# A change to a kernel

A Trainium2 kernel in raw Bass. Each change is traced through the code before it is run; then its result is given, and at the end why.

## The inputs

From the reference program:

~~~python
kernel_name = 'mk_prb_d1_jaxref_r2_76ea37'
_drawn_inputs = setup_inputs
def setup_inputs(seed: int=0):
    np.random.seed(seed)
    _w = jnp.asarray
    def _L0_attn_setup():
        import jax, jax.numpy as jnp
        import numpy as np
        HEADS = 8
        KS = 4
        ST = 2
        key = jax.random.key(seed)
        k1, k2, k3, k4 = jax.random.split(key, 4)
        B, L, C = (8, 1024, 512)
        s = C ** (-0.5)
        x = jax.random.normal(k1, (B, L, C), dtype=jnp.float32)
        w_qkv = jax.random.normal(k2, (C, 3 * C), dtype=jnp.float32) * s
        w_out = jax.random.normal(k3, (C, C), dtype=jnp.float32) * s
        b_out = jax.random.normal(k4, (C,), dtype=jnp.float32)
        return {'x': x, 'w_qkv': w_qkv, 'w_out': w_out, 'b_out': b_out}
    _L0_attn_in = _L0_attn_setup()
    def _L0_ffn_setup():
        import jax, jax.numpy as jnp
        import numpy as np
        BLOCK = 16
        _GRID = jnp.array([0.0, 0.5, 1.0, 1.5, 2.0, 3.0, 4.0, 6.0], dtype=jnp.float32)
        _MID = jnp.array([0.25, 0.75, 1.25, 1.75, 2.5, 3.5, 5.0], dtype=jnp.float32)
        def fp4_quant_dequant(x):
            shape = x.shape
            xb = x.reshape(shape[:-1] + (shape[-1] // BLOCK, BLOCK))
            scale = jnp.max(jnp.abs(xb), axis=-1, keepdims=True) / 6.0
            scale = jnp.maximum(scale, jnp.float32(1e-12))
            xn = xb / scale
            idx = jnp.searchsorted(_MID, jnp.abs(xn))
            q = _GRID[idx] * jnp.sign(xn) * scale
            return q.reshape(shape)
        def fp4_linear(x, w):
            xq = fp4_quant_dequant(x)
            wq = fp4_quant_dequant(w)
            return jnp.einsum('bsk,nk->bsn', xq, wq)
        key = jax.random.key(seed)
        k1, k2, k3, k4 = jax.random.split(key, 4)
        H, I = (512, 1408)
        x = jax.random.normal(k1, (4, 2048, H), dtype=jnp.float32)
        w_gate = jax.random.normal(k2, (I, H), dtype=jnp.float32) * 0.02
        w_up = jax.random.normal(k3, (I, H), dtype=jnp.float32) * 0.02
        w_down = jax.random.normal(k4, (H, I), dtype=jnp.float32) * 0.02
        return {'x': x, 'w_gate': w_gate, 'w_up': w_up, 'w_down': w_down}
    _L0_ffn_in = _L0_ffn_setup()
    _d = {'L0_attn_x': _L0_attn_in['x'], 'L0_attn_w_qkv': _L0_attn_in['w_qkv'], 'L0_attn_w_out': _L0_attn_in['w_out'], 'L0_attn_b_out': _L0_attn_in['b_out'], 'L0_ffn_w_gate': _L0_ffn_in['w_gate'], 'L0_ffn_w_up': _L0_ffn_in['w_up'], 'L0_ffn_w_down': _L0_ffn_in['w_down']}
    _x0 = _d['L0_attn_x']
    _d['L0_attn_x'] = jax.random.normal(jax.random.fold_in(jax.random.key(seed), 1), (8, 1024, 512), dtype=_x0.dtype)
    del _x0
    return _d
def setup_inputs(seed=0):
    import zlib
    import numpy as np
    out = dict(_drawn_inputs(seed))
    spreads = {}
    factors = {}
    for name, (base, spread) in spreads.items():
        noise = np.random.default_rng([zlib.crc32(name.encode()), seed]).standard_normal(out[name].shape)
        drawn = base * np.exp(spread * noise) if base else spread * noise
        out[name] = jnp.asarray(drawn.astype(out[name].dtype))
    for name, factor in factors.items():
        out[name] = (out[name] * factor).astype(out[name].dtype)
    return out
~~~

## The kernel

This version passes the check below. Parts that the changes do not touch are left out, as marked.

~~~python
from contextlib import ExitStack
from typing import NamedTuple
import numpy as np
import concourse.bass as bass
from concourse import mybir
ALU = mybir.AluOpType
ACT = mybir.ActivationFunctionType
F32 = mybir.dt.float32
F16 = mybir.dt.float16
I32 = mybir.dt.int32
AX = mybir.AxisListType
P = 128
B, L, C = 8, 1024, 512
HEADS = 8
DH = C // HEADS
FF = 1408
KC = C // P
FC = FF // P
TPB = L // P
NT = B * TPB
QB = 16
XB = C // QB
HB = FF // QB
BLK = 32
WIN = 4
NWIN = L // BLK + 1
ATT = TPB + 1
EDGE = TPB
EPS = 1e-5
NEG = -1e30
XN_GAIN = 2.0 ** 10
W_TOP = 2.0 ** 13
QKV_GAIN = 2.0 ** -19
SCALE_TOP = 2.0 ** 12
NUDGE = 1.0 + 2.0 ** -22
ROUND = 2.0 ** 22
ROUND_Y = ROUND * (1.0 - 2.0 ** -20)
ROUND_MIN = ROUND * 1.25
STAGES = ("maxima", "scales", "nudged", "inverse", "top", "power", "unit", "gained", "gains", "scaled", "rounder",
          "lifted", "rounded", "valued", "high", "low")
TURNS = [(0, 8), (8, 8), (16, 2 * FC - 16)]
PARTS = [(0, 1024), (1024, FF - 1024)]
CHUNKS = [(0, 512), (512, 512), (1024, FF - 1024)]
def constants():
    t = np.arange(P) % BLK
    s = np.arange(BLK)
    pt, ps = t[:, None] // 2, s[None, :] // 2
    first = np.where((ps == pt - 1) | (ps == pt), 0.0, NEG)
    second = np.where((ps == pt) | (ps == pt + 1), 0.0, NEG)
    edge = np.where(t[:, None] // WIN == s[None, :] // WIN, 0.0, NEG)
    masks = np.stack([np.stack([first, second], 1), np.stack([edge, edge], 1)], 1)
    valid = np.ones((P, 2, 2, HEADS))
    valid[:, 0, 0] = (t >= 2)[:, None]
    valid[:, 0, 1] = (t < BLK - 2)[:, None]
    valid[:, 1, 1] = 0.0
    valid[:WIN, 1, 0] = 0.0
    count = np.full((P, 3), 2.0)
    count[:2, 0] = 1.0
    count[P - 2:, 2] = 1.0
    small = np.concatenate([masks.reshape(P, -1), valid.reshape(P, -1), count], 1).astype(np.float32)
    return small, np.eye(P, dtype=np.float16)
LOOP = B - 2
PER = 6
UNITS = 3 * FC
NSMALL = 2 * 2 * BLK + 2 * 2 * HEADS + 3
def hold(engine, passed):
    engine.sem_inc(passed, 1)
def at(b, per_batch, k):
    return (b + 1) * per_batch + (k + 1)
def follow(steps, do, b, looped=False):
    for step in steps.split():
        c = b + step.count("+") - step.count("'")
        if (looped or "*" not in step) and (not isinstance(c, int) or 0 <= c < B):
            do[step[0]](c, int(step[1:].strip("+'*")))
def batches(engine, first, second, do):
    follow(first, do, -1)
    follow(second, do, -1)
# ... lines 78 to 85 left out
def since(engine, sem, count):
    if not isinstance(count, int) or count > 0:
        engine.wait_ge(sem, count)
class Rows(NamedTuple):
# ... lines 90 to 98 left out
    x_out: object
    def scales_of(self, k):
        return [self.scales[:, k, n, :] for n in range(4)]
def blocks(ap):
    return ap.rearrange("p (n q) -> p n q", q=QB)
def spread(ap):
    return ap.unsqueeze(2).to_broadcast([P, ap.shape[1], QB])
def scale(pool, q, v, s, i):
    since(pool, q["inverse"], i + 1)
    pool.tensor_tensor(blocks(v), blocks(v), spread(s[2]), ALU.mult).then_inc(q["scaled"], 1)
def value(pool, q, v, s, i, count=None):
    since(pool, q["rounded"], i + 1 if count is None else count)
    pool.tensor_tensor(blocks(v), blocks(v), spread(s[3]), ALU.mult).then_inc(q["valued"], 1)
def low(pool, q, v, h, i):
    since(pool, q["high"], i + 1)
    pool.tensor_tensor(h[:, 1], v, h[:, 0], ALU.subtract).then_inc(q["low"], 1)
def block_scales(dve, q, v, s, least, i):
    dve.tensor_reduce(s[0], blocks(v), AX.X, ALU.max, apply_absolute_value=True).then_inc(q["maxima"], 1)
    since(dve, q["maxima"], i + 1)
    dve.tensor_scalar(s[1], s[0], 1.0 / 6.0, least, ALU.mult, ALU.max).then_inc(q["scales"], 1)
    since(dve, q["scales"], i + 1)
    dve.tensor_scalar(s[2], s[1], NUDGE, None, ALU.mult).then_inc(q["nudged"], 1)
    since(dve, q["nudged"], i + 1)
    dve.reciprocal(s[2], s[2]).then_inc(q["inverse"], 1)
def row_gain(dve, q, s, g, gain, i):
    dve.tensor_reduce(g[:, 0:1], s[1], AX.X, ALU.max).then_inc(q["top"], 1)
    since(dve, q["top"], i + 1)
    dve.tensor_scalar(g[:, 1:2].bitcast(I32), g[:, 0:1].bitcast(I32), 0x7F800000, None,
                      ALU.bitwise_and).then_inc(q["power"], 1)
    since(dve, q["power"], i + 1)
    dve.reciprocal(g[:, 2:3], g[:, 1:2]).then_inc(q["unit"], 1)
    dve.tensor_tensor(g[:, 3:4], g[:, 1:2], gain, ALU.mult).then_inc(q["gains"], 1)
    since(dve, q["unit"], i + 1)
    dve.tensor_scalar(s[3], s[1], g[:, 2:3], -SCALE_TOP, ALU.mult, ALU.mult).then_inc(q["gained"], 1)
def rounded(dve, q, v, m, i):
    since(dve, q["rounder"], i + 1)
    dve.scalar_tensor_tensor(v, m, ROUND_MIN, v, ALU.max, ALU.add).then_inc(q["lifted"], 1)
    since(dve, q["lifted"], i + 1)
    dve.scalar_tensor_tensor(v, m, ROUND_MIN, v, ALU.max, ALU.subtract).then_inc(q["rounded"], 1)
def rounder(act, q, v, m, i):
    since(act, q["scaled"], i + 1)
    act.activation(m, v, ACT.Abs, scale=ROUND_Y).then_inc(q["rounder"], 1)
def high(act, q, v, h, i):
    since(act, q["valued"], i + 1)
    act.activation(h[:, 0], v, ACT.Copy).then_inc(q["high"], 1)
def attention(nc, x, w_qkv, w_out, b_out, w_gate, w_up, w_down, small, ident, part, normed, ready, late, idn, wsc,
              raw, rows):
    NQKV = 3 * C
    with ExitStack() as ctx:
        def sb(name, shape, dt=F32):
            return ctx.enter_context(nc.sbuf_tensor(name, shape, dt))
        def sem(name):
            return ctx.enter_context(nc.semaphore(name))
# ... lines 152 to 155 left out
        xt = space[:, ends[1]:ends[2]].rearrange("p (a k n) -> p a k n", a=2, k=KC)
# ... lines 157 to 168 left out
        xh = sb("xh", [P, 4, 2, C], F16)
# ... lines 170 to 188 left out
        acc = [ctx.enter_context(nc.psum_tensor(f"acc{i}", [P, 512], F32)) for i in range(2)]
        trp = ctx.enter_context(nc.psum_tensor("trp", [P, 2, KC, P], F16))
        wtr = ctx.enter_context(nc.psum_tensor("wtr", [P, 2, 4, P], F16))
        prj = ctx.enter_context(nc.psum_tensor("prj", [P, 512], F32))
        sps = ctx.enter_context(nc.psum_tensor("sps", [P, 2, 512], F32))
        ops = ctx.enter_context(nc.psum_tensor("ops", [P, KC, P], F32))
        w_in, o_in, c_in, b_in = [sem(f"w_in{k}") for k in range(KC)], sem("o_in"), sem("c_in"), sem("b_in")
        w_max, w_all, setup, w_hi, w_ready = sem("w_max"), sem("w_all"), sem("setup"), sem("w_hi"), sem("w_ready")
        e_zero, ve_zero, half_set, bias_set, gains = (sem("e_zero"), sem("ve_zero"), sem("half_set"),
                                                      sem("bias_set"), sem("gains"))
        wq_max = sem("wq_max")
        x_in = [sem(f"x_in{i}") for i in range(TPB)]
# ... lines 201 to 210 left out
        proj_done, biased, final = sem("proj_done"), sem("biased"), sem("final")
        pt_zero = sem("pt_zero")
        held = [sem(f"held_{e}") for e in ("dve", "pe", "pool", "sp")]
        stored = [sem(f"stored{i}") for i in range(4)]
        r_in = [sem(f"r_in{i}") for i in range(4)]
        kept = [sem(f"kept{i}") for i in range(4)]
        x_t = x.rearrange("b (i p) c -> (b i) p c", p=P)
        part_t = part.rearrange("(t p) c -> t p c", p=P)
# ... lines 219 to 227 left out
        def unit(b, j):
            return b + (FC - LOOP if j >= 3 else 0)
# ... lines 230 to 232 left out
        QKV = 2 * 8 + TPB
# ... lines 234 to 242 left out
        def q_use(n):
            return 12 * (n // 8) + n % 8
        def v_use(i):
            return 12 * (i // 4) + 8 + i % 4
# ... lines 247 to 277 left out
            def store(b, i):
                sp.wait_ge(final, at(b, TPB, i))
                hold(sp, held[3])
                sp.dma_start(part_t[b * TPB + i], res[:, i % 4, :]).then_inc(stored[i % 4], 16)
# ... lines 282 to 416 left out
        def _(dve):
# ... lines 418 to 517 left out
            def finish(b, i):
                dve.wait_ge(proj_done, at(b, TPB, i))
                dve.wait_ge(biased, at(b, TPB, i))
                dve.scalar_tensor_tensor(res[:, i % 4, :], prj[:, :], sc[:, 5:6], res[:, i % 4, :],
                                         ALU.mult, ALU.add).then_inc(final, 1)
            def normalize(b, i):
                dve.wait_ge(ln_done, at(b, 2, i // 4))
                dve.wait_ge(xlo_done, at(b, TPB, i - 4))
                dve.wait_ge(kept[i % 4], 16 * at(b, 2, i // 4 - 1))
                dve.tensor_scalar(xn[:, i % 4, :], xb[:, i, :], mv[:, i, 0:1], ln[:, i, 2:3],
                                  ALU.subtract, ALU.mult).then_inc(xn_done, 1)
            def unit_scales(b, j):
                m = bs[:, j % 2]
                dve.wait_ge(f_in[j % 3], 16 * at(b, 2, j // 3))
                dve.wait_ge(f["valued"], at(b, PER, j - 2))
                dve.tensor_reduce(m[:, 0], raw[:, j % 3, :].rearrange("p (n q) -> p n q", q=QB), AX.X, ALU.max,
                                  apply_absolute_value=True).then_inc(f["maxima"], 1)
                dve.wait_ge(f["maxima"], at(b, PER, j))
                dve.tensor_scalar(m[:, 1], m[:, 0], 1.0 / 6.0, 1e-12, ALU.mult, ALU.max).then_inc(f["scales"], 1)
                dve.wait_ge(f["scales"], at(b, PER, j))
                dve.tensor_scalar(m[:, 2], m[:, 1], NUDGE, None, ALU.mult).then_inc(f["nudged"], 1)
                dve.tensor_scalar(m[:, 3], m[:, 1], wsc[:, 6:7] if j % 3 < 2 else wsc[:, 7:8], -SCALE_TOP,
                                  ALU.mult, ALU.mult).then_inc(f["gained"], 1)
                dve.wait_ge(f["nudged"], at(b, PER, j))
                dve.reciprocal(m[:, 2], m[:, 2]).then_inc(f["inverse"], 1)
            def round_unit(b, j):
                v = raw[:, j % 3, :]
                dve.wait_ge(f["rounder"], at(b, PER, j))
                dve.scalar_tensor_tensor(v, wm, ROUND_MIN, v, ALU.max, ALU.add).then_inc(f["lifted"], 1)
                dve.wait_ge(f["lifted"], at(b, PER, j))
                dve.scalar_tensor_tensor(v, wm, ROUND_MIN, v, ALU.max, ALU.subtract).then_inc(f["rounded"], 1)
            def low_unit(b, j):
                dve.wait_ge(f["high"], at(b, PER, j))
                dve.tensor_tensor(wh[:, 1], raw[:, j % 3, :], wh[:, 0], ALU.subtract).then_inc(f["low"], 1)
            def first_scales(b, k):
                if isinstance(b, int) and b == B - 1:
                    dve.wait_ge(rows.x_in[k], 16)
                    block_scales(dve, rows.q, rows.raw[:, k, :], rows.scales_of(k), 1e-12 * XN_GAIN, k)
                    row_gain(dve, rows.q, rows.scales_of(k), rows.gains[:, k, :], wsc[:, 4:5], k)
            def first_rounded(b, k):
                if isinstance(b, int) and b == B - 1:
                    rounded(dve, rows.q, rows.raw[:, k, :], rows.rounder, k)
# ... lines 560 to 566 left out
            def unit_gains(b, n):
                if isinstance(b, int) and b == 0:
                    dve.wait_ge(m_done, 9)
                    dve.tensor_reduce(wsc[:, 0:1], tops[:, 0:6], AX.X, ALU.max).then_inc(m_top, 1)
                    dve.tensor_reduce(wsc[:, 1:2], tops[:, 6:9], AX.X, ALU.max).then_inc(m_top, 1)
                    dve.wait_ge(m_all, 2)
                    dve.tensor_scalar(wsc[:, 0:2], wsc[:, 2:4], 1.0 / 6.0, 1e-12, ALU.mult, ALU.max).then_inc(m_step, 1)
                    dve.wait_ge(m_step, 1)
                    dve.tensor_scalar(wsc[:, 2:4].bitcast(I32), wsc[:, 0:2].bitcast(I32), 0x7F800000, None,
                                      ALU.bitwise_and).then_inc(m_step, 1)
                    dve.wait_ge(m_step, 2)
                    dve.reciprocal(wsc[:, 6:8], wsc[:, 2:4]).then_inc(m_step, 1)
                    dve.tensor_scalar(wsc[:, 4:5], wsc[:, 2:3], SCALE_TOP ** -2 / XN_GAIN, None,
                                      ALU.mult).then_inc(m_step, 1)
                    dve.tensor_scalar(wsc[:, 5:6], wsc[:, 3:4], SCALE_TOP ** -2, None, ALU.mult).then_inc(m_step, 1)
                    dve.wait_ge(m_step, 5)
            batches(dve,
# ... lines 584 to 674 left out
        def _(pe):
# ... lines 676 to 738 left out
            def project_out(b, i):
                pe.wait_ge(o_lo, at(b, TPB, i))
                pe.wait_ge(final, at(b, TPB, i - 1))
                three_products(prj[:, :], [((oh[:, i % 4, 0, k], oh[:, i % 4, 1, k]),
                                                   (wo[:, 0, k], wo[:, 1, k])) for k in range(KC)]).then_inc(proj_done, 1)
            def turn_unit(b, j):
                pe.wait_ge(f["low"], at(b, PER, j))
                pe.wait_ge(f["out"], at(b, PER, j - 1))
                for a in range(2):
# ... lines 748 to 750 left out
            def turn_first(b, k):
                if isinstance(b, int) and b == B - 1:
                    pe.wait_ge(rows.q["low"], k + 1)
                    if k == 1:
                        pe.wait_ge(rows.x_out, 1)
                    for a in range(2):
                        for n in range(4):
                            last = pe.transpose(wtr[:, a, n, :], wh[:, a, n * P:(n + 1) * P], idn[:, :])
                    last.then_inc(rows.x_turned, 1)
            def weights_ready(b, n):
                if isinstance(b, int) and b == 0:
# ... lines 762 to 772 left out
def feed_forward(nc, normed, part, late, idn, wsc, rows, out):
    with ExitStack() as ctx:
        def sb(name, shape, dt=F32):
            return ctx.enter_context(nc.sbuf_tensor(name, shape, dt))
        def sem(name):
            return ctx.enter_context(nc.semaphore(name))
        xr, xm, xs, xg, xh, xt = rows.raw, rows.rounder, rows.scales, rows.gains, rows.split, rows.turned
        sg = sb("sg", [P, 2, 512])
        hv = sb("hv", [P, 2, FF])
        hm = sb("hm", [P, FF])
        hs = sb("hs", [P, 4, HB])
        hg = sb("hg", [P, 2, 4])
        hh = sb("hh", [P, 2, FF], F16)
        ht = sb("ht", [P, 2 * FC, P], F16)
        pr = sb("pr", [P, 2, C])
        fo = sb("fo", [P, 2, C])
        acc = [ctx.enter_context(nc.psum_tensor(f"gu{i}", [P, 512], F32)) for i in range(4)]
        trp = [ctx.enter_context(nc.psum_tensor(f"tr{i}", [P, 8, P], F16)) for i in range(2)]
        dps = [ctx.enter_context(nc.psum_tensor(f"dn{i}", [P, 512], F32)) for i in range(2)]
        xq, x_in, x_turned, x_out = rows.q, rows.x_in, rows.x_turned, rows.x_out
        p_in = [sem("p_in0"), sem("p_in1")]
        hq = {n: sem(f"h_{n}") for n in STAGES}
        h_turned, h_out = sem("h_turned"), sem("h_out")
        gu_done, silu_done, h_done = sem("gu_done"), sem("silu_done"), sem("h_done")
        down_done, final = sem("down_done"), sem("ffn_final")
        stored = [sem("fstored0"), sem("fstored1")]
        x_t = normed.rearrange("(t p) c -> t p c", p=P)
        part_t = part.rearrange("(t p) c -> t p c", p=P)
        out_t = out.rearrange("b (i p) c -> (b i) p c", p=P)
        block = ctx.enter_context(nc.Block())
        def steps(engine, step):
            for k in range(2):
                step(0, k)
            with engine.Fori(1, NT // 2 - 1) as pair:
                for k in range(2):
                    step(pair * 2, k)
            for k in range(2):
                step(NT - 2, k)
        def early(i):
            return not isinstance(i, int) or i < NT - 2
        held = [sem(f"fheld_{e}") for e in ("dve", "pe", "pool", "sp")]
        @block.sync
        def _(sp):
            for k in range(2):
                sp.dma_start(pr[:, k, :], part_t[k]).then_inc(p_in[k], 16)
            def store(i, k):
                since(sp, final, i + (k + 1))
                hold(sp, held[3])
                sp.dma_start(out_t[i + k], fo[:, k, :]).then_inc(stored[k], 16)
                if early(i):
                    sp.dma_start(pr[:, k, :], part_t[2:][i + k]).then_inc(p_in[k], 16)
            def step(i, k):
                if early(i):
                    since(sp, xq["low"], i + k + 1)
                    hold(sp, held[3])
                    sp.dma_start(xr[:, k, :], x_t[2:][i + k]).then_inc(x_in[k], 16)
                if k == 1:
                    store(i, 0)
                elif not isinstance(i, int) or i > 0:
                    store(i - 2, 1)
            steps(sp, step)
            store(NT - 2, 1)
            for q in stored:
                sp.wait_ge(q, 16 * NT // 2)
        @block.gpsimd
        def _(pool):
            def scale_hidden(t, k, n):
                lo, size = PARTS[n]
                scale(pool, hq, hv[:, k, lo:lo + size], [hs[:, m, lo // QB:(lo + size) // QB] for m in range(4)], t * 2 + n)
            hsc = [hs[:, n, :] for n in range(4)]
            scale_hidden(0, 0, 0)
            def step(i, k):
                t = i + k
                scale_hidden(t, k, 1)
                value(pool, hq, hv[:, k, :], hsc, t, t * 2 + 2)
                if early(i):
                    scale(pool, xq, xr[:, k, :], rows.scales_of(k), t + 2)
                low(pool, hq, hv[:, k, :], hh, t)
                if early(i):
                    value(pool, xq, xr[:, k, :], rows.scales_of(k), t + 2)
                    low(pool, xq, xr[:, k, :], xh, t + 2)
                if not (isinstance(i, int) and t == NT - 1):
                    scale_hidden(t + 1, 1 - k, 0)
            steps(pool, step)
        @block.vector
        def _(dve):
            hsc = [hs[:, n, :] for n in range(4)]
            def x_scales(i, k):
                since(dve, x_in[k], i * 8 + 16)
                block_scales(dve, xq, xr[:, k, :], rows.scales_of(k), 1e-12 * XN_GAIN, i + k)
                row_gain(dve, xq, rows.scales_of(k), xg[:, k, :], wsc[:, 4:5], i + k)
            def hidden_scales(t, k, n):
                lo, size = PARTS[n]
                since(dve, h_done, t * 3 + 2 + n)
                block_scales(dve, hq, hv[:, k, lo:lo + size], [hs[:, m, lo // QB:(lo + size) // QB] for m in range(4)],
                             1e-12, t * 2 + n)
            def hidden_rounded(t, k, n):
                lo, size = PARTS[n]
                rounded(dve, hq, hv[:, k, lo:lo + size], hm[:, lo:lo + size], t * 2 + n)
            def hidden(t, k, f):
                lo, n = CHUNKS[f]
                u = (3 * k + f) % 2
                since(dve, silu_done, t * 3 + (f + 1))
                dve.scalar_tensor_tensor(hv[:, k, lo:lo + n], acc[2 * u + 1][:, 0:n], xg[:, k, 3:4], sg[:, u, 0:n],
                                         ALU.mult, ALU.mult).then_inc(h_done, 1)
            def finish(i, k):
                since(dve, down_done, i + (k + 1))
                since(dve, p_in[k], i * 8 + 16)
                since(dve, stored[k], i * 8)
                dve.scalar_tensor_tensor(fo[:, k, :], dps[k][:, :], hg[:, k, 3:4], pr[:, k, :],
                                         ALU.mult, ALU.add).then_inc(final, 1)
            hidden(0, 0, 0)
            hidden(0, 0, 1)
            hidden_scales(0, 0, 0)
            hidden(0, 0, 2)
            def step(i, k):
                t = i + k
                last = isinstance(i, int) and t == NT - 1
                hidden_scales(t, k, 1)
                row_gain(dve, hq, hsc, hg[:, k, :], wsc[:, 5:6], t)
                hidden_rounded(t, k, 0)
                hidden_rounded(t, k, 1)
                if early(i):
                    x_scales(i + 2, k)
                if k == 1:
                    finish(i, 0)
                elif not isinstance(i, int) or i > 0:
                    finish(i - 2, 1)
                if early(i):
                    rounded(dve, xq, xr[:, k, :], xm[:, :], t + 2)
                if not last:
                    hidden(t + 1, 1 - k, 0)
                    hidden(t + 1, 1 - k, 1)
                    hidden_scales(t + 1, 1 - k, 0)
                    hidden(t + 1, 1 - k, 2)
            steps(dve, step)
            finish(NT - 2, 1)
        @block.scalar
        def _(act):
            def round_hidden(t, k, n):
                lo, size = PARTS[n]
                rounder(act, hq, hv[:, k, lo:lo + size], hm[:, lo:lo + size], t * 2 + n)
            def silu(i, k, f):
                n = CHUNKS[f][1]
                u = (3 * k + f) % 2
                since(act, gu_done, i * 3 + (f + 1))
                act.activation(sg[:, u, 0:n], acc[2 * u][:, 0:n], ACT.Silu, scale=xg[:, k, 3:4]).then_inc(silu_done, 1)
            def x_out_(i, k):
                since(act, x_turned, i + 1)
                act.activation(xt[:, k].rearrange("p a b c -> p (a b) c"), trp[0][:, :, :], ACT.Copy).then_inc(x_out, 1)
            def h_out_(i, n):
                lo, m = TURNS[n]
                since(act, h_turned, i * 3 + (n + 1))
                act.activation(ht[:, lo:lo + m, :], trp[(1 + n) % 2][:, 0:m, :], ACT.Copy).then_inc(h_out, 1)
            for f in range(3):
                silu(0, 0, f)
            round_hidden(0, 0, 0)
            def step(i, k):
                t = i + k
                round_hidden(t, k, 1)
                high(act, hq, hv[:, k, :], hh, t)
                if early(i):
                    rounder(act, xq, xr[:, k, :], xm[:, :], t + 2)
                last = isinstance(i, int) and t == NT - 1
                if not last:
                    silu(t + 1, 1 - k, 0)
                if early(i):
                    high(act, xq, xr[:, k, :], xh, t + 2)
                if not last:
                    silu(t + 1, 1 - k, 1)
                h_out_(t, 0)
                if not last:
                    silu(t + 1, 1 - k, 2)
                h_out_(t, 1)
                h_out_(t, 2)
                if not last:
                    round_hidden(t + 1, 1 - k, 0)
                if early(i):
                    x_out_(t + 2, k)
            steps(act, step)
        @block.tensor
        def _(pe):
            def turn_x(i, k):
                since(pe, xq["low"], i + 1)
                for a in range(2):
                    for c in range(KC):
                        last = pe.transpose(trp[0][:, a * KC + c, :], xh[:, a, c * P:(c + 1) * P], idn[:, :])
                last.then_inc(x_turned, 1)
            def turn_h(i, n):
                lo, m = TURNS[n]
                since(pe, hq["low"], i + 1)
                if n == 1:
                    since(pe, x_out, i + 2 if not (isinstance(i, int) and i > NT - 2) else NT)
                if n == 2:
                    since(pe, h_out, i * 3 + 1)
                for t in range(lo, lo + m):
                    a, c = divmod(t, FC)
                    last = pe.transpose(trp[(1 + n) % 2][:, t - lo, :], hh[:, a, c * P:(c + 1) * P], idn[:, :])
                last.then_inc(h_turned, 1)
            def gate_up(t, k, f):
                since(pe, x_out, t + 1)
                lo, n = CHUNKS[f]
                u = (3 * k + f) % 2
                since(pe, h_done, t * 3 + (f - 1))
                g, w = (acc[m][:, 0:n].rearrange("p (r j) -> p r j", j=P) for m in (2 * u, 2 * u + 1))
                for c in range(KC):
                    x_hi, x_lo = xt[:, k, 0, c], xt[:, k, 1, c]
                    g_hi, g_lo = (late[:, lo // P:(lo + n) // P, a, c, :] for a in range(2))
                    u_hi, u_lo = (late[:, FC + lo // P:FC + (lo + n) // P, a, c, :] for a in range(2))
                    pe.matmul(g, x_hi, g_hi, start=(c == 0), stop=False)
                    pe.matmul(g, x_hi, g_lo, start=False, stop=False)
                    pe.matmul(w, x_hi, u_hi, start=(c == 0), stop=False)
                    pe.matmul(w, x_hi, u_lo, start=False, stop=False)
                    pe.matmul(g, x_lo, g_hi, start=False, stop=(c == KC - 1))
                    last = pe.matmul(w, x_lo, u_hi, start=False, stop=(c == KC - 1))
                last.then_inc(gu_done, 1)
            def down(t, k, between):
                since(pe, final, t - 1)
                for n, (lo, m) in enumerate(TURNS):
                    since(pe, h_out, t * 3 + n + 1)
                    if n == 2:
                        between()
                    for at in range(lo, lo + m):
                        a, c = divmod(at, FC)
                        last = pe.matmul(dps[k][:, :], ht[:, at], late[:, 2 * FC + c, 0].rearrange("p n j -> p (n j)"), start=(at == 0), stop=(at == 2 * FC - 1))
                        if a == 0:
                            pe.matmul(dps[k][:, :], ht[:, at], late[:, 2 * FC + c, 1].rearrange("p n j -> p (n j)"), start=False, stop=False)
                last.then_inc(down_done, 1)
            for f in range(3):
                gate_up(0, 0, f)
            def step(i, k):
                t = i + k
                last = isinstance(i, int) and t == NT - 1
                if not last:
                    gate_up(t + 1, 1 - k, 0)
                    gate_up(t + 1, 1 - k, 1)
                turn_h(t, 0)
                if not last:
                    gate_up(t + 1, 1 - k, 2)
                turn_h(t, 1)
                turn_h(t, 2)
                down(t, k, lambda: turn_x(t + 2, k) if early(i) else None)
            steps(pe, step)
def build(nc, x, w_qkv, w_out, b_out, w_gate, w_up, w_down, small, ident, out):
    part = nc.dram_tensor("attended", (B * L, C), F32).ap()
    normed = nc.dram_tensor("normed", (B * L, C), F32).ap()
    ready = nc.dram_tensor("ready", (UNITS, P, 2, 4, P), F16).ap()
    with (nc.sbuf_tensor("late", [P, UNITS, 2, 4, P], F16) as late, nc.sbuf_tensor("idn", [P, P], F16) as idn,
          nc.sbuf_tensor("wsc", [P, 8], F32) as wsc, nc.sbuf_tensor("raw", [P, 3, C], F32) as raw,
          nc.sbuf_tensor("scales", [P, 2, 4, XB], F32) as scales, nc.sbuf_tensor("row_gains", [P, 2, 4], F32) as gains,
          nc.sbuf_tensor("split", [P, 2, C], F16) as split, nc.sbuf_tensor("turned", [P, 2, 2, 4, P], F16) as turned,
          ExitStack() as ctx):
        def sem(name):
            return ctx.enter_context(nc.semaphore(name))
        rows = Rows(raw[:, 0:2, :], raw[:, 2, :], scales, gains, split, turned, {n: sem(f"x_{n}") for n in STAGES},
                    [sem("fx_in0"), sem("fx_in1")], sem("x_turned"), sem("x_out"))
        attention(nc, x, w_qkv, w_out, b_out, w_gate, w_up, w_down, small, ident, part, normed, ready, late, idn, wsc,
                  raw, rows)
        feed_forward(nc, normed, part, late, idn, wsc, rows, out)
_INS = ["L0_attn_x", "L0_attn_w_qkv", "L0_attn_w_out", "L0_attn_b_out", "L0_ffn_w_gate", "L0_ffn_w_up", "L0_ffn_w_down"]
def kernel(**inputs):
    import concourse.bacc as bacc
    from concourse.bass_utils import run_bass_kernel_spmd
    nc = bacc.Bacc("TRN2", target_bir_lowering=False, num_devices=1)
    arrays, args = {}, []
    small, ident = constants()
    for name, a in [(n, np.ascontiguousarray(inputs[n])) for n in _INS] + [("small", small), ("ident", ident)]:
        arrays[f"in_{name}"] = a
        args.append(nc.dram_tensor(f"in_{name}", a.shape, mybir.dt.from_np(a.dtype), kind="ExternalInput").ap())
    out = nc.dram_tensor("out", (B, L, C), F32, kind="ExternalOutput").ap()
    build(nc, *args, out)
    r = run_bass_kernel_spmd(nc, [arrays], core_ids=[0])
    return r.results[0]["out"]
~~~

## The check

Each version is built for the chip and then run in the instruction-level simulator with its race detector on. The run must end, and the outputs must be finite and agree with the reference within bounds. A version can fail by a data race, a semaphore race, a deadlock, NaN or inf, wrong values, a read of memory that it has not written, or a refusal by the build. The simulator fills memory that was never written with NaN and refuses most reads of bytes that still belong to an earlier tile.

## Change 1, to the kernel above

~~~diff
--- before.py
+++ after.py
@@ -38,7 +38,6 @@
 ROUND_MIN = ROUND * 1.25
 STAGES = ("maxima", "scales", "nudged", "inverse", "top", "power", "unit", "gained", "gains", "scaled", "rounder",
           "lifted", "rounded", "valued", "high", "low")
-TURNS = [(0, 8), (8, 8), (16, 2 * FC - 16)]
 PARTS = [(0, 1024), (1024, FF - 1024)]
 CHUNKS = [(0, 512), (512, 512), (1024, FF - 1024)]
 def constants():
@@ -120,14 +119,13 @@
     dve.tensor_scalar(s[2], s[1], NUDGE, None, ALU.mult).then_inc(q["nudged"], 1)
     since(dve, q["nudged"], i + 1)
     dve.reciprocal(s[2], s[2]).then_inc(q["inverse"], 1)
-def row_gain(dve, q, s, g, gain, i):
+def row_scales(dve, q, s, g, i):
     dve.tensor_reduce(g[:, 0:1], s[1], AX.X, ALU.max).then_inc(q["top"], 1)
     since(dve, q["top"], i + 1)
     dve.tensor_scalar(g[:, 1:2].bitcast(I32), g[:, 0:1].bitcast(I32), 0x7F800000, None,
                       ALU.bitwise_and).then_inc(q["power"], 1)
     since(dve, q["power"], i + 1)
     dve.reciprocal(g[:, 2:3], g[:, 1:2]).then_inc(q["unit"], 1)
-    dve.tensor_tensor(g[:, 3:4], g[:, 1:2], gain, ALU.mult).then_inc(q["gains"], 1)
     since(dve, q["unit"], i + 1)
     dve.tensor_scalar(s[3], s[1], g[:, 2:3], -SCALE_TOP, ALU.mult, ALU.mult).then_inc(q["gained"], 1)
 def rounded(dve, q, v, m, i):
@@ -553,7 +551,9 @@
                 if isinstance(b, int) and b == B - 1:
                     dve.wait_ge(rows.x_in[k], 16)
                     block_scales(dve, rows.q, rows.raw[:, k, :], rows.scales_of(k), 1e-12 * XN_GAIN, k)
-                    row_gain(dve, rows.q, rows.scales_of(k), rows.gains[:, k, :], wsc[:, 4:5], k)
+                    row_scales(dve, rows.q, rows.scales_of(k), rows.gains[:, k, :], k)
+                    dve.tensor_tensor(rows.gains[:, k, 3:4], rows.gains[:, k, 1:2], wsc[:, 4:5], ALU.mult)\
+                        .then_inc(rows.q["gains"], 1)
             def first_rounded(b, k):
                 if isinstance(b, int) and b == B - 1:
                     rounded(dve, rows.q, rows.raw[:, k, :], rows.rounder, k)
@@ -770,29 +770,29 @@
                     "s8 a6 p1 t5+ v3+ p2 t6+ T2* t7+ p3 W2+ I0",
                     {"t": turn_rows, "q": project_qk, "v": project_v, "s": scores, "a": attend, "p": project_out,
                      "T": turn_unit, "W": weights_ready, "I": turn_first})
-def feed_forward(nc, normed, part, late, idn, wsc, rows, out):
+def feed_forward(nc, normed, part, late, wsc, rows, out):
     with ExitStack() as ctx:
         def sb(name, shape, dt=F32):
             return ctx.enter_context(nc.sbuf_tensor(name, shape, dt))
         def sem(name):
             return ctx.enter_context(nc.semaphore(name))
         xr, xm, xs, xg, xh, xt = rows.raw, rows.rounder, rows.scales, rows.gains, rows.split, rows.turned
-        sg = sb("sg", [P, 2, 512])
+        sg = sb("sg", [P, 3, 512])
         hv = sb("hv", [P, 2, FF])
         hm = sb("hm", [P, FF])
         hs = sb("hs", [P, 4, HB])
-        hg = sb("hg", [P, 2, 4])
+        hg = sb("hg", [P, 4])
+        hk = sb("hk", [P, 2])
         hh = sb("hh", [P, 2, FF], F16)
-        ht = sb("ht", [P, 2 * FC, P], F16)
+        ht = sb("ht", [P, 2, 2 * FC, P], F16)
         pr = sb("pr", [P, 2, C])
         fo = sb("fo", [P, 2, C])
-        acc = [ctx.enter_context(nc.psum_tensor(f"gu{i}", [P, 512], F32)) for i in range(4)]
-        trp = [ctx.enter_context(nc.psum_tensor(f"tr{i}", [P, 8, P], F16)) for i in range(2)]
+        acc = [ctx.enter_context(nc.psum_tensor(f"gu{i}", [P, 512], F32)) for i in range(6)]
         dps = [ctx.enter_context(nc.psum_tensor(f"dn{i}", [P, 512], F32)) for i in range(2)]
-        xq, x_in, x_turned, x_out = rows.q, rows.x_in, rows.x_turned, rows.x_out
+        xq, x_in, x_out = rows.q, rows.x_in, rows.x_out
         p_in = [sem("p_in0"), sem("p_in1")]
         hq = {n: sem(f"h_{n}") for n in STAGES}
-        h_turned, h_out = sem("h_turned"), sem("h_out")
+        xt_in, ht_in = [sem("xt_in0"), sem("xt_in1")], [sem("ht_in0"), sem("ht_in1")]
         gu_done, silu_done, h_done = sem("gu_done"), sem("silu_done"), sem("h_done")
         down_done, final = sem("down_done"), sem("ffn_final")
         stored = [sem("fstored0"), sem("fstored1")]
@@ -800,181 +800,169 @@
         part_t = part.rearrange("(t p) c -> t p c", p=P)
         out_t = out.rearrange("b (i p) c -> (b i) p c", p=P)
         block = ctx.enter_context(nc.Block())
+        DRAIN = 3
         def steps(engine, step):
-            for k in range(2):
-                step(0, k)
-            with engine.Fori(1, NT // 2 - 1) as pair:
+            for t in range(4):
+                step(t - t % 2, t % 2)
+            with engine.Fori(2, NT // 2 - 2) as pair:
                 for k in range(2):
                     step(pair * 2, k)
-            for k in range(2):
-                step(NT - 2, k)
-        def early(i):
-            return not isinstance(i, int) or i < NT - 2
+            for t in range(NT - 4, NT + DRAIN):
+                step(t - t % 2, t % 2)
+        def has(i, n):
+            return not isinstance(i, int) or 0 <= i + n < NT
         held = [sem(f"fheld_{e}") for e in ("dve", "pe", "pool", "sp")]
         @block.sync
         def _(sp):
             for k in range(2):
                 sp.dma_start(pr[:, k, :], part_t[k]).then_inc(p_in[k], 16)
-            def store(i, k):
-                since(sp, final, i + (k + 1))
-                hold(sp, held[3])
-                sp.dma_start(out_t[i + k], fo[:, k, :]).then_inc(stored[k], 16)
-                if early(i):
-                    sp.dma_start(pr[:, k, :], part_t[2:][i + k]).then_inc(p_in[k], 16)
+            sp.wait_ge(xq["low"], 1)
+            sp.dma_start(xr[:, 0, :], x_t[2]).then_inc(x_in[0], 16)
             def step(i, k):
-                if early(i):
-                    since(sp, xq["low"], i + k + 1)
+                t, o = i + k, 1 - k
+                if has(i, k + 3):
+                    since(sp, xq["low"], t + 2)
                     hold(sp, held[3])
-                    sp.dma_start(xr[:, k, :], x_t[2:][i + k]).then_inc(x_in[k], 16)
-                if k == 1:
-                    store(i, 0)
-                elif not isinstance(i, int) or i > 0:
-                    store(i - 2, 1)
+                    sp.dma_start(xr[:, o, :], x_t[3:][t]).then_inc(x_in[o], 16)
+                if has(i, k - 3):
+                    since(sp, final, t - 2)
+                    hold(sp, held[3])
+                    sp.dma_start(out_t[i + (k - 3)], fo[:, o, :]).then_inc(stored[o], 16)
+                    if has(i, k - 1):
+                        sp.dma_start(pr[:, o, :], part_t[i + (k - 1)]).then_inc(p_in[o], 16)
+                if has(i, k - 1):
+                    since(sp, hq["low"], t)
+                    since(sp, down_done, t - 2)
+                    hold(sp, held[3])
+                    sp.dma_start_transpose(ht[:, o], hh[:, :, :].rearrange("p a c -> p (a c)")).then_inc(ht_in[o], 16)
+                if has(i, k + 2):
+                    since(sp, xq["low"], t + 3)
+                    since(sp, gu_done, t * 3 + 3)
+                    hold(sp, held[3])
+                    sp.dma_start_transpose(xt[:, k].rearrange("p a n j -> p (a n) j"),
+                                           xh[:, :, :].rearrange("p a c -> p (a c)")).then_inc(xt_in[k], 16)
             steps(sp, step)
-            store(NT - 2, 1)
             for q in stored:
                 sp.wait_ge(q, 16 * NT // 2)
+        hsc = [hs[:, n, :] for n in range(4)]
+        def part_of(n):
+            lo, size = PARTS[n]
+            return slice(lo, lo + size), [hs[:, m, lo // QB:(lo + size) // QB] for m in range(4)]
         @block.gpsimd
         def _(pool):
             def scale_hidden(t, k, n):
-                lo, size = PARTS[n]
-                scale(pool, hq, hv[:, k, lo:lo + size], [hs[:, m, lo // QB:(lo + size) // QB] for m in range(4)], t * 2 + n)
-            hsc = [hs[:, n, :] for n in range(4)]
-            scale_hidden(0, 0, 0)
+                cols, s = part_of(n)
+                scale(pool, hq, hv[:, k, cols], s, t * 2 + n)
             def step(i, k):
-                t = i + k
-                scale_hidden(t, k, 1)
-                value(pool, hq, hv[:, k, :], hsc, t, t * 2 + 2)
-                if early(i):
+                t, o = i + k, 1 - k
+                if has(i, k - 1):
+                    value(pool, hq, hv[:, o, :], hsc, t - 1, t * 2)
+                    low(pool, hq, hv[:, o, :], hh, t - 1)
+                if has(i, k + 2):
                     scale(pool, xq, xr[:, k, :], rows.scales_of(k), t + 2)
-                low(pool, hq, hv[:, k, :], hh, t)
-                if early(i):
                     value(pool, xq, xr[:, k, :], rows.scales_of(k), t + 2)
+                if has(i, k):
+                    scale_hidden(t, k, 0)
+                if has(i, k + 2):
                     low(pool, xq, xr[:, k, :], xh, t + 2)
-                if not (isinstance(i, int) and t == NT - 1):
-                    scale_hidden(t + 1, 1 - k, 0)
+                if has(i, k):
+                    scale_hidden(t, k, 1)
             steps(pool, step)
         @block.vector
         def _(dve):
-            hsc = [hs[:, n, :] for n in range(4)]
-            def x_scales(i, k):
-                since(dve, x_in[k], i * 8 + 16)
-                block_scales(dve, xq, xr[:, k, :], rows.scales_of(k), 1e-12 * XN_GAIN, i + k)
-                row_gain(dve, xq, rows.scales_of(k), xg[:, k, :], wsc[:, 4:5], i + k)
-            def hidden_scales(t, k, n):
-                lo, size = PARTS[n]
-                since(dve, h_done, t * 3 + 2 + n)
-                block_scales(dve, hq, hv[:, k, lo:lo + size], [hs[:, m, lo // QB:(lo + size) // QB] for m in range(4)],
-                             1e-12, t * 2 + n)
-            def hidden_rounded(t, k, n):
-                lo, size = PARTS[n]
-                rounded(dve, hq, hv[:, k, lo:lo + size], hm[:, lo:lo + size], t * 2 + n)
             def hidden(t, k, f):
                 lo, n = CHUNKS[f]
-                u = (3 * k + f) % 2
+                if f == 0:
+                    since(dve, hq["low"], t - 1)
+                    since(dve, xq["gains"], t + 1)
                 since(dve, silu_done, t * 3 + (f + 1))
-                dve.scalar_tensor_tensor(hv[:, k, lo:lo + n], acc[2 * u + 1][:, 0:n], xg[:, k, 3:4], sg[:, u, 0:n],
+                dve.scalar_tensor_tensor(hv[:, k, lo:lo + n], acc[2 * f + 1][:, 0:n], xg[:, k, 3:4], sg[:, f, 0:n],
                                          ALU.mult, ALU.mult).then_inc(h_done, 1)
+            def hidden_scales(t, k, n):
+                cols, s = part_of(n)
+                since(dve, h_done, t * 3 + 2 + n)
+                block_scales(dve, hq, hv[:, k, cols], s, 1e-12, t * 2 + n)
+            def hidden_rounded(t, k, n):
+                cols, _ = part_of(n)
+                rounded(dve, hq, hv[:, k, cols], hm[:, cols], t * 2 + n)
             def finish(i, k):
                 since(dve, down_done, i + (k + 1))
+                since(dve, hq["gains"], i + (k + 1))
                 since(dve, p_in[k], i * 8 + 16)
                 since(dve, stored[k], i * 8)
-                dve.scalar_tensor_tensor(fo[:, k, :], dps[k][:, :], hg[:, k, 3:4], pr[:, k, :],
+                dve.scalar_tensor_tensor(fo[:, k, :], dps[k][:, :], hk[:, k:k + 1], pr[:, k, :],
                                          ALU.mult, ALU.add).then_inc(final, 1)
-            hidden(0, 0, 0)
-            hidden(0, 0, 1)
-            hidden_scales(0, 0, 0)
-            hidden(0, 0, 2)
             def step(i, k):
-                t = i + k
-                last = isinstance(i, int) and t == NT - 1
-                hidden_scales(t, k, 1)
-                row_gain(dve, hq, hsc, hg[:, k, :], wsc[:, 5:6], t)
-                hidden_rounded(t, k, 0)
-                hidden_rounded(t, k, 1)
-                if early(i):
-                    x_scales(i + 2, k)
-                if k == 1:
-                    finish(i, 0)
-                elif not isinstance(i, int) or i > 0:
-                    finish(i - 2, 1)
-                if early(i):
+                t, o = i + k, 1 - k
+                if has(i, k - 3):
+                    finish(i + (k - 3 - o), o)
+                if has(i, k):
+                    hidden(t, k, 0)
+                if has(i, k + 2):
+                    since(dve, x_in[k], i * 8 + 32)
+                    block_scales(dve, xq, xr[:, k, :], rows.scales_of(k), 1e-12 * XN_GAIN, t + 2)
+                    row_scales(dve, xq, rows.scales_of(k), xg[:, k, :], t + 2)
+                if has(i, k - 1):
+                    since(dve, final, t - 2)
+                    dve.tensor_tensor(hk[:, o:o + 1], hg[:, 1:2], wsc[:, 5:6], ALU.mult).then_inc(hq["gains"], 1)
+                if has(i, k):
+                    hidden(t, k, 1)
+                if has(i, k + 2):
                     rounded(dve, xq, xr[:, k, :], xm[:, :], t + 2)
-                if not last:
-                    hidden(t + 1, 1 - k, 0)
-                    hidden(t + 1, 1 - k, 1)
-                    hidden_scales(t + 1, 1 - k, 0)
-                    hidden(t + 1, 1 - k, 2)
+                if has(i, k):
+                    hidden_scales(t, k, 0)
+                    hidden(t, k, 2)
+                    hidden_scales(t, k, 1)
+                if has(i, k + 2):
+                    dve.tensor_tensor(xg[:, k, 3:4], xg[:, k, 1:2], wsc[:, 4:5], ALU.mult).then_inc(xq["gains"], 1)
+                if has(i, k):
+                    since(dve, hq["valued"], t)
+                    since(dve, hq["gains"], t)
+                    row_scales(dve, hq, hsc, hg, t)
+                    hidden_rounded(t, k, 0)
+                    hidden_rounded(t, k, 1)
             steps(dve, step)
-            finish(NT - 2, 1)
         @block.scalar
         def _(act):
             def round_hidden(t, k, n):
-                lo, size = PARTS[n]
-                rounder(act, hq, hv[:, k, lo:lo + size], hm[:, lo:lo + size], t * 2 + n)
-            def silu(i, k, f):
+                cols, _ = part_of(n)
+                rounder(act, hq, hv[:, k, cols], hm[:, cols], t * 2 + n)
+            def silu(t, k, f):
                 n = CHUNKS[f][1]
-                u = (3 * k + f) % 2
-                since(act, gu_done, i * 3 + (f + 1))
-                act.activation(sg[:, u, 0:n], acc[2 * u][:, 0:n], ACT.Silu, scale=xg[:, k, 3:4]).then_inc(silu_done, 1)
-            def x_out_(i, k):
-                since(act, x_turned, i + 1)
-                act.activation(xt[:, k].rearrange("p a b c -> p (a b) c"), trp[0][:, :, :], ACT.Copy).then_inc(x_out, 1)
-            def h_out_(i, n):
-                lo, m = TURNS[n]
-                since(act, h_turned, i * 3 + (n + 1))
-                act.activation(ht[:, lo:lo + m, :], trp[(1 + n) % 2][:, 0:m, :], ACT.Copy).then_inc(h_out, 1)
-            for f in range(3):
-                silu(0, 0, f)
-            round_hidden(0, 0, 0)
+                if f == 0:
+                    since(act, xq["gains"], t + 1)
+                since(act, gu_done, t * 3 + (f + 1))
+                act.activation(sg[:, f, 0:n], acc[2 * f][:, 0:n], ACT.Silu, scale=xg[:, k, 3:4]).then_inc(silu_done, 1)
             def step(i, k):
-                t = i + k
-                round_hidden(t, k, 1)
-                high(act, hq, hv[:, k, :], hh, t)
-                if early(i):
+                t, o = i + k, 1 - k
+                if has(i, k - 1):
+                    since(act, ht_in[k], i * 8)
+                    high(act, hq, hv[:, o, :], hh, t - 1)
+                if has(i, k):
+                    silu(t, k, 0)
+                    silu(t, k, 1)
+                if has(i, k + 2):
                     rounder(act, xq, xr[:, k, :], xm[:, :], t + 2)
-                last = isinstance(i, int) and t == NT - 1
-                if not last:
-                    silu(t + 1, 1 - k, 0)
-                if early(i):
+                if has(i, k):
+                    silu(t, k, 2)
+                if has(i, k + 2):
+                    since(act, xt_in[o], (i + 2 * k) * 8)
                     high(act, xq, xr[:, k, :], xh, t + 2)
-                if not last:
-                    silu(t + 1, 1 - k, 1)
-                h_out_(t, 0)
-                if not last:
-                    silu(t + 1, 1 - k, 2)
-                h_out_(t, 1)
-                h_out_(t, 2)
-                if not last:
-                    round_hidden(t + 1, 1 - k, 0)
-                if early(i):
-                    x_out_(t + 2, k)
+                if has(i, k):
+                    round_hidden(t, k, 0)
+                    round_hidden(t, k, 1)
             steps(act, step)
         @block.tensor
         def _(pe):
-            def turn_x(i, k):
-                since(pe, xq["low"], i + 1)
-                for a in range(2):
-                    for c in range(KC):
-                        last = pe.transpose(trp[0][:, a * KC + c, :], xh[:, a, c * P:(c + 1) * P], idn[:, :])
-                last.then_inc(x_turned, 1)
-            def turn_h(i, n):
-                lo, m = TURNS[n]
-                since(pe, hq["low"], i + 1)
-                if n == 1:
-                    since(pe, x_out, i + 2 if not (isinstance(i, int) and i > NT - 2) else NT)
-                if n == 2:
-                    since(pe, h_out, i * 3 + 1)
-                for t in range(lo, lo + m):
-                    a, c = divmod(t, FC)
-                    last = pe.transpose(trp[(1 + n) % 2][:, t - lo, :], hh[:, a, c * P:(c + 1) * P], idn[:, :])
-                last.then_inc(h_turned, 1)
-            def gate_up(t, k, f):
-                since(pe, x_out, t + 1)
+            def gate_up(i, k, f):
+                if f == 0:
+                    if isinstance(i, int) and i == 0:
+                        pe.wait_ge(x_out, k + 1)
+                    else:
+                        since(pe, xt_in[k], i * 8)
                 lo, n = CHUNKS[f]
-                u = (3 * k + f) % 2
-                since(pe, h_done, t * 3 + (f - 1))
-                g, w = (acc[m][:, 0:n].rearrange("p (r j) -> p r j", j=P) for m in (2 * u, 2 * u + 1))
+                since(pe, h_done, (i + k) * 3 + (f - 2))
+                g, w = (acc[m][:, 0:n].rearrange("p (r j) -> p r j", j=P) for m in (2 * f, 2 * f + 1))
                 for c in range(KC):
                     x_hi, x_lo = xt[:, k, 0, c], xt[:, k, 1, c]
                     g_hi, g_lo = (late[:, lo // P:(lo + n) // P, a, c, :] for a in range(2))
@@ -986,32 +974,22 @@
                     pe.matmul(g, x_lo, g_hi, start=False, stop=(c == KC - 1))
                     last = pe.matmul(w, x_lo, u_hi, start=False, stop=(c == KC - 1))
                 last.then_inc(gu_done, 1)
-            def down(t, k, between):
-                since(pe, final, t - 1)
-                for n, (lo, m) in enumerate(TURNS):
-                    since(pe, h_out, t * 3 + n + 1)
-                    if n == 2:
-                        between()
-                    for at in range(lo, lo + m):
-                        a, c = divmod(at, FC)
-                        last = pe.matmul(dps[k][:, :], ht[:, at], late[:, 2 * FC + c, 0].rearrange("p n j -> p (n j)"), start=(at == 0), stop=(at == 2 * FC - 1))
-                        if a == 0:
-                            pe.matmul(dps[k][:, :], ht[:, at], late[:, 2 * FC + c, 1].rearrange("p n j -> p (n j)"), start=False, stop=False)
+            def down(i, k):
+                since(pe, final, i + (k - 1))
+                since(pe, ht_in[k], i * 8 + 16)
+                for at in range(2 * FC):
+                    a, c = divmod(at, FC)
+                    w_hi, w_lo = (late[:, 2 * FC + c, b].rearrange("p n j -> p (n j)") for b in range(2))
+                    last = pe.matmul(dps[k][:, :], ht[:, k, at], w_hi, start=(at == 0), stop=(at == 2 * FC - 1))
+                    if a == 0:
+                        pe.matmul(dps[k][:, :], ht[:, k, at], w_lo, start=False, stop=False)
                 last.then_inc(down_done, 1)
-            for f in range(3):
-                gate_up(0, 0, f)
             def step(i, k):
-                t = i + k
-                last = isinstance(i, int) and t == NT - 1
-                if not last:
-                    gate_up(t + 1, 1 - k, 0)
-                    gate_up(t + 1, 1 - k, 1)
-                turn_h(t, 0)
-                if not last:
-                    gate_up(t + 1, 1 - k, 2)
-                turn_h(t, 1)
-                turn_h(t, 2)
-                down(t, k, lambda: turn_x(t + 2, k) if early(i) else None)
+                if has(i, k):
+                    for f in range(3):
+                        gate_up(i, k, f)
+                if has(i, k - 2):
+                    down(i - 2, k)
             steps(pe, step)
 def build(nc, x, w_qkv, w_out, b_out, w_gate, w_up, w_down, small, ident, out):
     part = nc.dram_tensor("attended", (B * L, C), F32).ap()
@@ -1028,7 +1006,7 @@
                     [sem("fx_in0"), sem("fx_in1")], sem("x_turned"), sem("x_out"))
         attention(nc, x, w_qkv, w_out, b_out, w_gate, w_up, w_down, small, ident, part, normed, ready, late, idn, wsc,
                   raw, rows)
-        feed_forward(nc, normed, part, late, idn, wsc, rows, out)
+        feed_forward(nc, normed, part, late, wsc, rows, out)
 _INS = ["L0_attn_x", "L0_attn_w_qkv", "L0_attn_w_out", "L0_attn_b_out", "L0_ffn_w_gate", "L0_ffn_w_up", "L0_ffn_w_down"]
 def kernel(**inputs):
     import concourse.bacc as bacc
~~~

### Trace

1. The diff, hunk by hunk.
- `TURNS` is removed.
- `row_gain` becomes `row_scales` without the gain multiply; `first_scales` issues that multiply itself on `q["gains"]`.
- Buffers: `sg` gets 3 slots, `hg` is single, `hk` is new, `ht` is doubled; `acc` has 6 banks, `trp` goes; `xt_in`, `ht_in` replace `h_turned`, `h_out`.
- `steps` runs t = 0..3, a loop over pairs 2..29, then t = 60..66, gated by `has`.
- SP: loads move ahead; two `dma_start_transpose` fill `ht` and `xt`.
- Pool, DVE, ACT and PE steps are reordered; `turn_x`, `turn_h`, `x_out_`, `h_out_` go, with their waits on `x_turned`, `h_turned`, `h_out`.
- `idn` is no longer passed.

2. Space. PSUM: 6 + 2 = 8 banks, which fits. SBUF: `sg` grows 2048 bytes, `ht` grows 22 × 128 × 2 = 5632 bytes. In this block `late` is 67584 bytes, `raw` 6144, `sg` 6144, `hv` 11264, `hm` 5632, `hh` 5632, `ht` 11264, `pr` and `fo` 8192: near 130 KiB with the rest, far below the limit.

3. The transposes. They are issued from SP, fp16, destination SBUF, 128 partitions (a multiple of 16), which meets the constraints on the Trainium skill's page "DMA: Bandwidth & Descriptors"; both are on one stream. What the builder makes of a [128, 2816] source into a [128, 22, 128] destination, the Trainium skill does not say; this stays open.

4. Load and transpose counts. `first_rows` and `first_low` are left out; the old code waited `x_in[k] >= i*8+16` with i = 2 for tile 2, i.e. 32, so each `x_in[k]` stands at 16 on entry. New: DVE waits `x_in[k] >= i*8+32`: t=0 gives 32, met by the pre-loop load of tile 2; t=1 gives 32 on `x_in[1]`, loaded at SP step 0. At t=30, 30×8+32 = 272 = 16 × 17 loads (tiles 0, 2, .., 32). Correct. `gate_up` at t=2 waits `xt_in[0] >= 16`, tile 2 from SP step 0. `down(i-2,k)` at t=2 waits `ht_in[0] >= 16`, tile 0 from SP step 1. At t=65: i−2 = 62, `ht_in[1] >= 512` = 32 transposes. These match.

5. Deadlock test on step t. Pool `value` of hidden t−1 needs DVE's step t−1; ACT `high` follows; Pool `low` follows. DVE `rounded(xq)` needs ACT `rounder`, which needs Pool `scale(xq)`, behind `low` of t−1. SP's xt transpose waits `xq["low"] >= t+3`, Pool step t, which needs ACT `high(xq)`, waiting `xt_in[o]` from SP step t−1. DVE `finish` of t−3 needs `down` at PE step t−1, needing SP step t−2. Every edge points backwards; no cycle forms.

6. `xg[:, k, 3:4]`: read by `silu(t)` and `hidden(t)`, rewritten for tile t+2 after `hidden_scales(t,k,1)`. That call waits `h_done >= 3t+3`, and `hidden(t,k,2)` waited `silu_done >= 3t+3`. Both readers are complete. `hk`: written behind `final >= t-2`, read behind `hq["gains"]`. `hg[:, 1:2]` was waited through `power` in the previous step and is rewritten behind `hq["gains"] >= t`. Closed.

7. `hs`, single-buffered. Rows 1 and 2 are rewritten by `hidden_scales(t,k,0)`. Pool read row 2 in `scale_hidden(t-1, .., n)`; DVE waited `rounder >= 2t` in step t−1, which follows `scaled`. Row 3 is written in `row_scales` behind `hq["valued"] >= t`. Is the read of row 3 ordered? `value` waits only `hq["rounded"] >= 2t`. Those increments are DVE instructions issued after the `gained` write, with no wait on `gained`; in the old order the same chain held, and the DVE queue is strict FIFO with several operations between. The reordering leaves this edge as it was in kind, a low risk.

8. `hh`, single: ACT `high(t-1)` overwrites it; the transpose of tile t−2 read it into `ht[:, k]`. Wait `ht_in[k] >= i*8`: t=2 gives 16 (tile 0), t=3 gives `ht_in[1] >= 16` (tile 1). Pool's `low` follows `high`. `xh`: `high(xq, t+2)` waits `xt_in[o] >= (i+2k)*8`: t=0 gives 0, skipped; t=1 gives `xt_in[0] >= 16` (tile 2); t=2 gives `xt_in[1] >= 16` (tile 3). At t=0 the earlier reader is attention's transpose of tile 1, whose lines are partly left out; ACT passes `gu_done` first, and the block boundary is unchanged.

9. `xt[:, k]` overwritten with tile t+2: readers are `gate_up(t)`, done at `gu_done = 3t+3`; SP waits exactly that. `ht[:, o]` for tile t−1: reader `down(t-3)`, count t−2; waited. `xr[:, o]` for tile t+3: waits `xq["low"] >= t+2`, tile t+1 finished. Closed.

10. `acc[2f]`, `sg[:, f]`: `gate_up(t,f)` waits `h_done >= 3t+f-2`, which is `hidden(t-1,f)`, itself behind `silu`. `silu(t,f)` follows `gu_done`, so `sg` is free too. `hv[:, k]`: `hidden` waits `hq["low"] >= t-1`, tile t−2. `hm`: ACT `round_hidden(t)` follows `scaled`, after DVE's waits in step t; the last reader incremented `rounded`, which Pool waited in `value(t-1)` before `scale_hidden(t)`. `xm` likewise through Pool's `value(xq)`. No gap appears.

11. Semaphores with two DMAs in flight. `xt_in[k]`: tile t+4 is issued after `gu_done` of t+2, which waited the earlier one in full. `ht_in` likewise through `down_done`; `p_in`, `stored` through `final`: the store of tile t−3 follows `finish`, which waited `stored` for tile t−5. `x_in` through `low`. Each is ordered.

12. Loop indices. `out_t[i + (k - 3)]` with i = pair×2 runs 1..56 in range; `part_t[i+k-1]` 3..58. `since` takes register expressions such as `(i + 2*k)*8` and `t - 2`, all non-negative from pair 2. In the tail, `finish(i+k-3-o, o)` at t=66: i=62, k=1, tile 63, `p_in[1] >= 512`: 1 + 31 loads. The final `stored` waits of 512 match 32 stores each.

13. `x_in[0]` before the loop: the DMA of tile 2 is issued after `xq["low"] >= 1`, as the old step 0 did. `hold` is omitted there, which touches only `held[3]`.

14. Weighing. No count disagrees, no cycle exists, and each reused buffer has a closing wait. The riskiest new accesses are the transposing DMAs into `xt[:, k]` and `ht[:, o]`, closed by `since(sp, gu_done, t * 3 + 3)` and `since(sp, down_done, t - 2)`. What remains is the builder's handling of the 2-D to 3-D transpose (refusal or layout) and same-engine orderings. The forecast is a pass, with moderate confidence.

Verdict before the run: it passes the check (chance of passing: 62 in 100).

### Result

The version passed the check. It also gave the right result on a Trainium2 chip.

## Why change 1 passed

A near version failed with a data race:

~~~text
RaceCondition: Single-core race (core 0)
WRITE(hk) without proper synchronization with prior op READ(hk) which is DVE instruction #1513, but this WRITE is only synchronized with DVE instructions through #1511.
Prior Instruction I-7322 : DVE TensorScalarPtr wait:S[p_in0]>=16 out=[dt.float32@fo_set:[[1024, 128], [1, 512]]] in=[dt.float32@dn0_set:[[512, 128], [1, 512]], dt.float32@hk_set:[[2, 128], [1, 1]], dt.float32@pr_set:[[1024, 128], [1, 512]]] op0=AluOpType.mult reverse0=False op1=AluOpType.add reverse1=False apply_transpose=False is_tensor_scalar_addr=False is_scalar_tensor_tensor=True is_tensor_tensor_scan=False negate_second_output=False  update:S[ffn_final]++1
[cut]
~~~

From that version to this one:

~~~diff
--- before.py
+++ after.py
@@ -897,6 +897,4 @@
                 if has(i, k - 3):
                     finish(i + (k - 3 - o), o)
-                if has(i, k - 1):
-                    dve.tensor_tensor(hk[:, o:o + 1], hg[:, 1:2], wsc[:, 5:6], ALU.mult).then_inc(hq["gains"], 1)
                 if has(i, k):
                     hidden(t, k, 0)
@@ -905,4 +903,7 @@
                     block_scales(dve, xq, xr[:, k, :], rows.scales_of(k), 1e-12 * XN_GAIN, t + 2)
                     row_scales(dve, xq, rows.scales_of(k), xg[:, k, :], t + 2)
+                if has(i, k - 1):
+                    since(dve, final, t - 2)
+                    dve.tensor_tensor(hk[:, o:o + 1], hg[:, 1:2], wsc[:, 5:6], ALU.mult).then_inc(hq["gains"], 1)
                 if has(i, k):
                     hidden(t, k, 1)
@@ -917,4 +918,5 @@
                 if has(i, k):
                     since(dve, hq["valued"], t)
+                    since(dve, hq["gains"], t)
                     row_scales(dve, hq, hsc, hg, t)
                     hidden_rounded(t, k, 0)
~~~

The tightest place is `hk`, new in this change. The write of `hk[:, o:o + 1]` for tile t−1 reuses the column that `finish` read for tile t−3 earlier in the same DVE step. Both are DVE instructions. The message shows that the race detector does not take queue order as protection between these two DVE instructions: in the near version the write stood directly behind `finish` with no wait, and was reported as synchronized only through #1511 while the `finish` read (`hk_set`, `p_in0`, `ffn_final`) was #1513. That is likely step t=3, where `finish(0, 0)` waits `p_in0 >= 16` and then column 0 is rewritten for tile 2.

The passing version moves the write and puts `since(dve, final, t - 2)` before it. `finish` of tile t−3 is the (t−2)-th increment of `final`, so at t=3 the wait is 1, exactly that read. The third hunk adds `since(dve, hq["gains"], t)`, which orders the rewrite of the single `hg` after the gain multiply has read `hg[:, 1:2]`; no run shown tests its absence separately.

The rule comes from the message. The Trainium skill's page "VectorE: DVE Perf Modes" measures stale data for a same-engine read-after-write; for write-after-read it gives no measurement, and no chip result is shown for the near version.

The trace in hindsight. Step 6 decided it: it names both waits that the near version lacked. Step 14 ranked the transposing DMAs as riskiest instead of `hk`.

Step 12's ranges hold: in the loop i runs from 4 to 58, so `i + (k - 3)` runs 1..56 and `i + (k - 1)` runs 3..58.

Step 7 closed `hs` row 3 on FIFO order; the result leaves it standing. The result settles step 3's transpose doubt, on the chip too. Steps 4 and 8 rested in part on lines of `attention` that are left out.

To carry over. When a change makes one engine rewrite a small per-slot scalar that an earlier instruction of the same engine reads, look for a wait on that reader's completion semaphore and recount its value for the first trip where both run. The race detector does not accept queue order alone there.
